# A change to a kernel

A Trainium2 kernel in raw Bass. Each change is traced through the code before it is run; then its result is given, and at the end why.

## The inputs

The reference program's inputs, by name, type and shape:

~~~text
x: float32 [4, 512, 128]
ctx_1024: float32 [4, 32, 128]
mask_Bx1xSxS2_ik1: int32 [4, 1, 512, 32]
g_xattn: float32 [4]
g_ffn: float32 [4]
L0_xattn_Wq: float32 [128, 128]
L0_xattn_bq: float32 [128]
L0_xattn_Wk: float32 [128, 128]
L0_xattn_bk: float32 [128]
L0_xattn_Wv: float32 [128, 128]
L0_xattn_bv: float32 [128]
L0_xattn_Wo: float32 [128, 128]
L0_xattn_bo: float32 [128]
L0_ffn_ln_scale: float32 [128]
L0_ffn_ln_bias: float32 [128]
L0_ffn_gate_w: float32 [8, 128]
L0_ffn_Wg: float32 [8, 128, 256]
L0_ffn_Wu: float32 [8, 128, 256]
L0_ffn_Wd: float32 [8, 256, 128]
L0_ffn_sWg: float32 [128, 256]
L0_ffn_sWu: float32 [128, 256]
L0_ffn_sWd: float32 [256, 128]
L1_xattn_ln1_g: float32 [128]
L1_xattn_ln1_b: float32 [128]
L1_xattn_ln2_g: float32 [128]
L1_xattn_ln2_b: float32 [128]
L1_xattn_Wq: float32 [128, 128]
L1_xattn_Wk: float32 [128, 128]
L1_xattn_Wv: float32 [128, 128]
L1_xattn_Wfc: float32 [128, 128]
L1_ffn_router_w: float32 [128, 8]
L1_ffn_w1: float32 [8, 128, 512]
L1_ffn_w2: float32 [8, 512, 128]
L1_ffn_bias: float32 [1, 1, 128]
L2_xattn_Wv: float32 [8, 8]
L2_xattn_Wk: float32 [8, 8]
L2_xattn_Wq: float32 [8, 8]
L2_xattn_Wout: float32 [128, 128]
L2_xattn_bout: float32 [128]
L2_ffn_router_w: float32 [8, 128]
L2_ffn_expert_bias: float32 [8]
L2_ffn_w1: float32 [8, 256, 128]
L2_ffn_w3: float32 [8, 256, 128]
L2_ffn_w2: float32 [8, 128, 256]
L2_ffn_sw1: float32 [2, 256, 128]
L2_ffn_sw3: float32 [2, 256, 128]
L2_ffn_sw2: float32 [2, 128, 256]
L3_xattn_Wq: float32 [128, 128]
L3_xattn_bq: float32 [128]
L3_xattn_Wv: float32 [128, 128]
L3_xattn_bv: float32 [128]
L3_ffn_Wr: float32 [128, 8]
L3_ffn_W1: float32 [8, 128, 512]
L3_ffn_b1: float32 [8, 512]
L3_ffn_W2: float32 [8, 512, 128]
L3_ffn_b2: float32 [8, 128]
~~~

## The kernel

This version passes the check below. Parts that the changes do not touch are left out, as marked.

~~~python
import concourse.bass as bass
from concourse import mybir
from contextlib import ExitStack
F32 = mybir.dt.float32
BF16 = mybir.dt.bfloat16
I32 = mybir.dt.int32
U32 = mybir.dt.uint32
ALU = mybir.AluOpType
ACT = mybir.ActivationFunctionType
AX = mybir.AxisListType
P = 128
B, S, D, KEYS = 4, 512, 128, 32
TOK = B * S
# ... lines 14 to 20 left out
E = 8
EPS = 1e-5
LAYERS = 4
TOPK = [2, 2, 2, 1]
WIDE = 512
FC = [2, 4, 2, 4]
# ... lines 27 to 29 left out
ROW = P + 1
NOWHERE = 2 * TOK
TILES = [(k * TOK + E * (P - 1)) // P for k in TOPK]
TILES[1] = SEG * CAP // P
# ... lines 34 to 39 stand in the diff
        def sb(name, shape, dt=F32):
            return ctx.enter_context(nc.sbuf_tensor(name, shape, dt))
        def sem(name):
            return ctx.enter_context(nc.semaphore(name))
        x = sb("x", [P, NTILE, D])
        ctx_sb = sb("ctx_sb", [P, D])
        ctxn = sb("ctxn", [P, D])
# ... lines 47 to 53 left out
        blockw = sb("blockw", [P, 3, P])
        tg = sb("tg", [P, 8])
        brow = sb("brow", [P, P])
        w1 = [sb("w1_0", [P, E + 1, WIDE]), sb("w1_1", [P, E, WIDE]), sb("w1_2", [P, E + 2, WIDE])]
# ... lines 58 to 64 stand in the diff
        vblk = sb("vblk", [P, B, NC, VW])
        v3 = sb("v3", [KEYS, B, D])
        xn = sb("xn", [P, GT, D])
        xT = sb("xT", [P, S])
# ... lines 69 to 73 left out
        xn2 = sb("xn2", [P, GT, D])
# ... lines 75 to 87 left out
        topi = sb("topi", [P, GT, 8], U32)
# ... lines 89 to 95 left out
        pos = sb("pos", [P, NTILE, 2], U32)
# ... lines 97 to 106 left out
        valid = sb("valid", [P, MAXT])
# ... lines 108 to 111 left out
        pad_r = sb("pad_r", [1, E], I32)
        gat = sb("gat", [P, 2, S])
        hsh = sb("hsh", [P, 4, S])
        xg = sb("xg", [P, RING, ROW])
# ... lines 116 to 124 stand in the diff
        before = sb("before", [P, P], BF16)
        onesb = sb("onesb", [P, P], BF16)
        ones = sb("ones", [1, P])
        minus_half = sb("minus_half", [P, 2 * GT])
# ... lines 129 to 135 left out
        seg_at = sb("seg_at", [P, TILES[1]])
        zeros = sb("zeros", [P, ROW])
        bank = [ctx.enter_context(nc.psum_tensor(f"bank{i}", [P, 512], F32)) for i in range(8)]
        slots = nc.dram_tensor("slots", [E * REGION, ROW], F32, kind="Internal").ap()
        slots1 = nc.dram_tensor("slots1", [SEG * CAP, ROW], F32, kind="Internal").ap()
        result = nc.dram_tensor("result", [2 * TOK, D], F32, kind="Internal").ap()
        C = {n: cols[:, i:i + 1] for i, n in enumerate(
            ["bq0", "bk0", "ln1_g", "ln1_b", "ln2_g", "ln2_b", "ffn_g", "ffn_b", "bq3", "bv3"])}
        router = [cols[:, 10 + E * l:10 + E * (l + 1)] for l in range(LAYERS)]
        R = {n: i * P for i, n in enumerate(["bv0", "bo0", "bo2", "bv3", "ffn1"])}
# ... lines 146 to 151 left out
        SCALE = [HD ** -0.5, HD ** -0.5, D ** -0.5, 1.0]
# ... lines 153 to 159 left out
        ld_w = [sem(f"ld_w{l}") for l in range(LAYERS)]
# ... lines 161 to 164 left out
        names = [
            "c_stat", "c_root", "c_norm", "c_t", "c_T", "c_k", "c_kT", "c_v", "c_blk",
            "a_stat", "a_root", "r_stat", "r_root", "stat2", "root2", "p_self",
            "a_sc", "a_sc2", "a_xt", "a_xT", "a_q", "a_qT", "a_s", "a_sub", "a_exp", "a_pt", "a_pT", "a_pv", "a_o",
            "a_ot", "a_oT", "a_pr", "a_x", "x_done",
# ... lines 170 to 176 stand in the diff
        filled = [sem(f"filled{q}") for q in range(RING)]
        put = [sem(f"put{q}") for q in range(RING)]
        back = [sem(f"back{g}") for g in range(NG)]
# ... lines 180 to 186 stand in the diff
            return 16 * sum(len(range(q, TILES[i], n)) for i in range(l))
        def g_at(l, g):
            return l * NG + g
        def n_at(l, n):
            return l * NTILE + n
        PERIOD = [GT, GT, GT, 3]
        AT = [dict(context=-4, combine=-8, stats=-8, scale=-7, tokens=-6, queries=-5,
                   next_context=20, stats_r=9, scale_r=10, stats2=10, tokens_r=11, scale2=11, tokens_r2=12, logits=12, pick=13,
                   ranks=13, place=14, scatter=14),
              dict(combine=-8, stats=-8, scale=-7, stats2=-6, scale2=-5, tokens=-4, queries=-3,
                   next_context=20, stats_r=9, scale_r=10, tokens_r=11, logits=11, pick=12, ranks=12, place=13, scatter=13),
              dict(combine=-8, stats=-8, scale=-7, tokens=-6, queries=-5,
                   next_context=20, stats_r=9, scale_r=10, tokens_r=11, logits=11, pick=12, ranks=12, place=13, scatter=13),
              dict(combine=-8, stats=-8, scale=-7, tokens=-6, queries=-5,
                   stats_r=5, scale_r=6, tokens_r=7, logits=8, pick=8, ranks=9, place=9, scatter=10)]
# ... lines 202 to 207 left out
        def last_step(l):
            return max(AT[l]["place"], AT[l]["scatter"] + 3) + PERIOD[l] * (NG - 1)
        def walk(l, tile, pieces, part=None):
            for s in range(min(AT[l].values()), last_step(l) + 1):
# ... lines 212 to 216 left out
                if part is not None and FIRST_PART[l] <= s < FIRST_PART[l] + len(shared_parts(l)):
                    part(l, *shared_parts(l)[s - FIRST_PART[l]])
        def rest_of_parts(l, part, between=None):
# ... lines 220 to 222 left out
            if between is not None:
# ... lines 224 to 226 left out
        def numbers(engine, table, start, n, top):
            return nc.values_load_multi_w_load_instructions(
                table[0:1, bass.ds(start, n) if not isinstance(start, int) else slice(start, start + n)],
                engines=[engine], min_val=0, max_val=top,
                skip_runtime_bounds_check_because="the table's entries are clamped when it is made")[1]
        def steps(eng, tiles, step, engine=None):
            def experts_of(first, k, n):
                if engine is None:
                    return {}
                if engine[1] == 1:
# ... lines 237 to 252 stand in the diff
        block = ctx.enter_context(nc.Block())
        @block.sync
        def _(sp):
            x_rows = x_d.rearrange("(t p) d -> p t d", p=P)
            sp.dma_start(ctx_sb[:], ctx_d).then_inc(ld_ctx, 16)
            sp.dma_start(x[:, 0:GT], x_rows[:, 0:GT]).then_inc(ld_x, 16)
            sp.dma_start(cols[:], cols_d).then_inc(ld_small, 16)
            sp.dma_start(attnw[:, 0:4], attnw_d[:, 0:4]).then_inc(ld_small, 16)
            sp.dma_start(rows[:], rows_d.to_broadcast([P, 5 * P + 16])).then_inc(ld_small, 16)
            sp.dma_start(x[:, GT:], x_rows[:, GT:]).then_inc(ld_more_x, 16)
            sp.dma_start(mask_i, mask_d).then_inc(ld_mask, 16)
            sp.dma_start(attnw[:, 4:], attnw_d[:, 4:]).then_inc(ld_attn, 16)
            sp.dma_start(w1[0][:], w1_d[0]).then_inc(ld_w[0], 16)
            sp.dma_start(w2[0][:, 0:(E + 1) * 2], w2_d[0]).then_inc(ld_w[0], 16)
            sp.wait_ge(const, 1)
            sp.dma_start(slots1.rearrange("(t p) d -> p t d", p=P),
                         zeros[:].unsqueeze(1).to_broadcast([P, SEG * CAP // P, ROW])).then_inc(zero_done, 16)
            for h in range(HEADS):
                sp.dma_start(small[h * HD:(h + 1) * HD], small_d).then_inc(ld_heads, 16)
            for l in (1, 2):
                sp.dma_start(w1[l][:], w1_d[l]).then_inc(ld_w[l], 16)
                sp.dma_start(w2[l][:], w2_d[l]).then_inc(ld_w[l], 16)
            for l in range(LAYERS):
                src = slots1 if l == 1 else slots
                if l != 1:
                    npad = sum(1 for i in range(l + 1) if i != 1)
                    sp.wait_ge(Z["m_pad"], npad)
                    for r in numbers(mybir.EngineType.SP, pad_r, 0, E, E * REGION - P):
                        sp.dma_start(slots[bass.ds(r, P), :], zeros[:]).then_inc(padded, 16)
                    sp.wait_ge(padded, 16 * E * npad)
                else:
                    sp.wait_ge(zero_done, 16)
                sp.wait_ge(scat[l], 16 * TOPK[l] * NTILE)
                sp.wait_ge(Z["m_tab"], l + 1)
                base = tile_base(l)
                def load(s, k, q, r):
                    if k >= RING:
                        sp.wait_ge(Z["t_x"], s + (base - RING + 1))
                        sp.wait_ge(Z["t_id"], s + (base - RING + 1))
                    sp.dma_start(xg[:, q, :], src[bass.ds(r, P), :]).then_inc(filled[q], 16)
                def starts(first, n):
                    if l == 1:
                        return [(first + i) * P for i in range(n)]
                    return numbers(mybir.EngineType.SP, tab_r, first, n, E * REGION - P)
                n = TILES[l]
                turns = n // RING - 1
                for s, r in enumerate(starts(0, RING)):
                    load(s, s, s, r)
                with sp.Fori(0, turns) as turn:
                    for k, r in enumerate(starts(turn * RING + RING, RING)):
                        load(turn * RING + (RING + k), RING, k, r)
                s = RING * (turns + 1)
# ... lines 305 to 307 left out
                for q in range(RING):
                    sp.wait_ge(put[q], ring_base(l + 1, q))
                for g in range(NG):
                    for k in range(TOPK[l]):
                        r0 = k * TOK + g * S
                        sp.dma_start(pay[:, k, g * GT:(g + 1) * GT, 0:D],
                                     result[r0:r0 + S, :].rearrange("(t p) d -> p t d", p=P)).then_inc(back[g], 16)
                if l == 0:
# ... lines 316 to 322 stand in the diff
                sp.dma_start(out_d[g * S:(g + 1) * S, :].rearrange("(t p) d -> p t d", p=P),
                             x[:, g * GT:(g + 1) * GT]).then_inc(out_done, 16)
            sp.wait_ge(out_done, 16 * NG)
        @block.gpsimd
        def _(pool):
            pool.memset(zeros[:], 0.0).then_inc(const, 1)
            pool.memset(ident[:], 0.0)
# ... lines 330 to 345 left out
            pool.iota(pay[:, :, :, D], [[TOK, 2], [P, NTILE]], base=0, channel_multiplier=1, allow_small_or_imprecise_dtypes=True)
            pool.drain()
            pool.affine_select(out=ident[:], in_=ident[:], compare_op=ALU.not_equal, fill=1.0, base=0,
# ... lines 349 to 371 left out
            def roots(i, lo, hi, done):
                pool.tensor_scalar(shift[i][:, lo:hi], mv[i][:, lo:hi, 0], -1.0, None, ALU.mult)
                own(pool.tensor_scalar(rstd[i][:, lo:hi], mv[i][:, lo:hi, 1], EPS, None, ALU.add))
                own(pool.tensor_tensor(rstd[i][:, lo:hi], rstd[i][:, lo:hi], minus_half[:, lo:hi], ALU.pow))
                pool.tensor_tensor(shift[i][:, lo:hi], shift[i][:, lo:hi], rstd[i][:, lo:hi],
                                   ALU.mult).then_inc(done, 1)
# ... lines 378 to 392 left out
            def scatter_rows(k, half):
                def scatter(l, g):
                    if k >= TOPK[l]:
                        return
                    pool.wait_ge(Z["r_pos"], g_at(l, g) + 1)
                    if k == 1:
                        pool.wait_ge(Z["r_rows"], g_at(l, g) + 1)
                    if l == 1 and g == 0 and k == half == 0:
                        pool.wait_ge(zero_done, 16)
                    for t in range(g * GT + half * GT // 2, g * GT + (half + 1) * GT // 2):
                        pool.indirect_dma_start(
                            out=(slots1 if l == 1 else slots)[:, :],
                            out_offset=bass.IndirectOffsetOnAxis(ap=pos[:, t, k:k + 1], axis=0),
                            in_=pay[:, k, t, :], in_offset=None,
                            bounds_check=(SEG * CAP if l == 1 else E * REGION) - 1, oob_is_err=False).then_inc(scat[l], 16)
                return scatter
# ... lines 409 to 411 left out
            for l in range(LAYERS):
                at = AT[l]
                walk(l, lambda l, s: None, [
                    (at["stats"], GROUPS, root),
                    (at["context"] if l == 0 else 0, (0,) if l == 0 else (), context),
                    (at["stats_r"], GROUPS, root_routed),
                    *([(at["stats2"], GROUPS, root2)] if l < 2 else []),
# ... lines 419 to 437 stand in the diff
            def context(l, g=0):
                src = ctxTn if l == 1 else ctxT
                out = bank[5]
                if l == 0:
                    pe.wait_ge(ld_ctx, 16)
                    pe.transpose(out[:, 0:P], ctx_sb[:], ident[:])
                    pe.wait_ge(Z["c_norm"], 1)
                    pe.transpose(out[:, P:2 * P], ctxn[:], ident[:]).then_inc(Z["c_t"], 1)
# ... lines 446 to 468 left out
            def transpose_tokens(l, g):
# ... lines 470 to 473 left out
                for t in range(GT):
                    last = pe.transpose(bank[0][:, t * P:(t + 1) * P], xn[:, t, :], ident[:])
# ... lines 476 to 481 left out
            def tile(l, s):
                if l == 3:
                    return
                if 0 <= s - 1 < NTILE:
# ... lines 486 to 490 left out
                    for c in range(NC):
                        last = pe.transpose(bank[4][:, c * P:(c + 1) * P], pt[:, c, :], ident[:])
# ... lines 493 to 503 left out
                if 0 <= s - 4 < NTILE:
# ... lines 505 to 508 left out
                    pe.transpose(bank[5][:, 0:P], o[:, n % 2, :], ident[:]).then_inc(Z["a_ot"], 1)
# ... lines 510 to 561 left out
            def transpose_routed2(l, g):
                pe.wait_ge(Z["r_sc2"], g + 1)
                pe.wait_ge(Z["r_xT"], g_at(l, g) + 1)
                for t in range(GT):
                    last = pe.transpose(bank[1][:, t * P:(t + 1) * P], xn2[:, t, :], ident[:])
# ... lines 567 to 582 left out
            def ranks(l, g):
# ... lines 584 to 587 left out
                def add(out, w, counts, n, start=False, stop=False):
                    if l == 1:
                        return pe.matmul(out, w[:], counts.to_broadcast([P, n, 2, E]), start=start, stop=stop)
                    for k in range(TOPK[l]):
                        last = pe.matmul(out, w[:], counts[:, :, k:k + 1, :].to_broadcast([P, n, 2, E]),
                                         start=start and k == 0, stop=stop and k == TOPK[l] - 1)
                    return last
                pe.matmul(out, onesb[:], row_base[l == 1][:].unsqueeze(1).to_broadcast([P, GT, 2, E]), start=True, stop=False)
                for u in range(g):
                    add(out, onesb, gsum[:, u:u + 1], GT)
                for t in range(GT - 1):
                    add(out[:, t + 1:], onesb, picks[:, g, t:t + 1], GT - 1 - t)
                last = add(out, before, picks[:, g], GT, stop=True)
                if g == NG - 1:
                    total = bank[BANK_R[l][2]][:, GT * SEG:(GT + 1) * SEG].rearrange("p (t k e) -> p t k e", t=1, k=2)
                    for u in range(g):
                        add(total, onesb, gsum[:, u:u + 1], 1, start=u == 0)
                    for t in range(GT):
                        last = add(total, onesb, picks[:, g, t:t + 1], 1, stop=t == GT - 1)
                last.then_inc(Z["r_rank"], 1)
            def spread_tables(l):
                if l == 1:
                    return
                n = TILES[l]
# ... lines 612 to 614 left out
            def shared(l, g, i):
                n = 2 * (NG * grown(NSH, l) + NSH[l] * g) + i
                if i < 2 * NSH[l]:
                    j, c = i // 2, i % 2
                    if g == 0 and i == 0:
                        pe.wait_ge(ld_w[l], 32)
# ... lines 621 to 623 left out
                    pe.matmul(bank[2 + c][:], w1[l][:, E + j, c * P:(c + 1) * P], xfT[:, g * S:(g + 1) * S],
                              start=True, stop=True)
                    pe.matmul(bank[4 + c][:], w1[l][:, E + j, (2 + c) * P:(3 + c) * P], xfT[:, g * S:(g + 1) * S],
# ... lines 627 to 634 left out
                    for c in range(i):
                        last = pe.matmul(bank[6 + g % 2][:, t * P:(t + 1) * P], hsh[:, c, t * P:(t + 1) * P],
                                         w2[l][:, E * 2 + c, :], start=c == 0, stop=c == i - 1)
                last.then_inc(Z["s_y"], 1)
# ... lines 639 to 645 stand in the diff
                    pe.wait_ge(filled[q], (s + (RING - q)) * (16 // RING) + ring_base(l, q))
# ... lines 647 to 686 stand in the diff
            for l in range(LAYERS):
                three = GROUPS if l == 3 else ()
                at = AT[l]
                walk(l, tile, [
# ... lines 691 to 699 left out
                pe.wait_ge(ld_w[l], 16 * (4 if l == 3 else 2))
                rest_of_parts(l, shared, spread_tables)
                pe.wait_ge(Z["m_tab"], l + 1)
                experts(l)
        @block.scalar
        def _(act):
            def context(l, g=0):
                src = bank[5]
                if l == 0:
# ... lines 709 to 711 left out
                    act.copy(ctxT[:], src[:, 0:P])
                    act.activation(ctxTn[:], src[:, P:2 * P], ACT.Identity, bias=C["ln1_b"],
                                       scale=C["ln1_g"])
                    act.drain()
                    for i, keys in enumerate((ctxT, ctxTn)):
                        for b in range(B):
                            last = act.copy(ctxR[:, i, b], keys[:, b * KEYS:(b + 1) * KEYS].unsqueeze(1)
                                            .to_broadcast([P, HC, KEYS]))
                    last.then_inc(Z["c_T"], 1)
                act.wait_ge(Z["c_k"], l + 1)
                if l in (0, 3):
                    act.activation(kT[:], src[:, 0:P], ACT.Identity,
                                   bias=C["bk0" if l == 0 else "bv3"]).then_inc(Z["c_kT"], 1)
                else:
                    act.copy(kT[:], src[:, 0:P]).then_inc(Z["c_kT"], 1)
            def next_context(l, g):
                context(l + 1)
            def scale(dst, src, i, lo, done):
                for t in range(GT):
                    last = act.activation(dst(t), src(t), ACT.Identity, bias=shift[i][:, lo + t:lo + t + 1],
# ... lines 732 to 741 left out
            def scale_routed(l, g):
                act.wait_ge(Z["r_root"], g_at(l, g) + 1)
                scale(lambda t: pay[:, 0, g * GT + t, 0:D], lambda t: x[:, g * GT + t, :], 0, GT, Z["r_sc"])
            def scale_routed2(l, g):
# ... lines 746 to 748 left out
                scale(lambda t: xn2[:, t, :], lambda t: pay[:, 0, g * GT + t, 0:D], 1, GT, Z["r_sc2"])
            def copy_tokens(l, g):
# ... lines 751 to 753 left out
                if l == 1:
                    act.activation(xT[:], bank[0][:], ACT.Identity, bias=C["ln2_b"], scale=C["ln2_g"]).then_inc(Z["a_xT"], 1)
                else:
                    act.copy(xT[:], bank[0][:]).then_inc(Z["a_xT"], 1)
            def copy_queries(l, g):
                act.wait_ge(Z["a_q"], g_at(l, g) + 1)
                if l in (0, 3):
                    act.activation(qT[:, g % 2], bank[0][:], ACT.Identity,
                                   bias=C["bq0" if l == 0 else "bq3"]).then_inc(Z["a_qT"], 1)
                else:
                    act.copy(qT[:, g % 2], bank[0][:]).then_inc(Z["a_qT"], 1)
            def tile(l, s):
                if l == 3:
                    return
                if 0 <= s - 1 < NTILE:
# ... lines 769 to 772 left out
                    act.copy(probT[:, n % 2].rearrange("p c n -> p (c n)"), bank[4][:]).then_inc(Z["a_pT"], 1)
                if 0 <= s - 4 < NTILE:
# ... lines 775 to 778 left out
                    act.copy(oT[:, n % 2, :], bank[5][:, 0:P]).then_inc(Z["a_oT"], 1)
# ... lines 780 to 785 left out
            def copy3(l, g):
                act.wait_ge(Z["a_pt"], n_at(3, g) + 1)
                act.wait_ge(Z["a_pr"], n_at(3, g))
                act.copy(probT[0:KEYS, 0].rearrange("p t n -> p (t n)"), bank[4][0:KEYS, :]).then_inc(Z["a_pT"], 1)
            def copy_routed(l, g):
                act.wait_ge(Z["r_xt"], g_at(l, g) + 1)
                act.copy(xfT[:, g * S:(g + 1) * S], bank[1][:]).then_inc(Z["r_xT"], 1)
                if TOPK[l] == 2:
                    act.wait_ge(Z["r_sc"], g_at(l, g) + 1)
                    act.copy(pay[:, 1, g * GT:(g + 1) * GT, 0:D],
                             pay[:, 0, g * GT:(g + 1) * GT, 0:D]).then_inc(Z["r_rows"], 1)
            def copy_routed2(l, g):
# ... lines 798 to 800 left out
                act.activation(xnT[:], bank[1][:], ACT.Identity, bias=C["ffn_b"], scale=C["ffn_g"]).then_inc(Z["r_xT2"], 1)
# ... lines 802 to 804 left out
            def shared(l, g, i):
                if i < 2 * NSH[l]:
                    n, c = 2 * (NG * grown(NSH, l) + NSH[l] * g) + i, i % 2
                    act.wait_ge(Z["s_h"], n + 1)
                    if n >= 2:
                        act.wait_ge(Z["s_act"], n - 1)
# ... lines 811 to 854 stand in the diff
                walk(l, tile, [
                    (at["context"] if l == 0 else 0, (0,) if l == 0 else (), context),
                    (at["next_context"] if l < 3 else 0, (0,) if l < 3 else (), next_context),
# ... lines 858 to 862 left out
                    (at["scale_r"], GROUPS, scale_routed),
                    (at["tokens_r"], GROUPS, copy_routed),
                    *([(at["scale2"], GROUPS, scale_routed2),
# ... lines 866 to 871 stand in the diff
            dve.wait_ge(const, 2)
            def statistics(i, src, lo, done):
                dve.drain()
# ... lines 875 to 890 left out
            def stats2(l, g):
                if g_at(l, g):
                    dve.wait_ge(Z["root2"], g_at(l, g))
                if l == 0:
                    dve.wait_ge(Z["r_sc"], g + 1)
                    statistics(1, lambda t: pay[:, 0, g * GT + t, 0:D], GT, Z["stat2"])
# ... lines 897 to 899 left out
            def prepare(l, g):
                dve.wait_ge(ld_mask, 16)
                dve.tensor_scalar(maskT[:], mask_i, 0.0, -1e20, ALU.is_equal, ALU.mult)
                dve.wait_ge(tg_done, 1)
                dve.tensor_scalar(brow[:], rows[:, R["ffn1"]:R["ffn1"] + P], tg[:, 5:6], None, ALU.mult)
            def context(l, g=0):
                if l == 0:
# ... lines 907 to 911 left out
                    dve.tensor_scalar(ctxn[:], ctx_sb[:], mv[0][:, GT, 0:1], rstd[0][:, GT:GT + 1], ALU.subtract,
                                      ALU.mult).then_inc(Z["c_norm"], 1)
                    dve.tensor_copy(vblk[:, :, :, HC * HD:VW].rearrange("p b c j -> p (b c) j"),
                                    chunkmask[:].unsqueeze(1).to_broadcast([P, B * NC, HC]))
                if l == 2:
                    dve.wait_ge(ld_heads, 16 * HEADS)
                    for i in range(3):
                        last = dve.tensor_tensor(blockw[:, i, :].rearrange("p (h e) -> p h e", h=HEADS),
                                                 small[:, i, :].unsqueeze(1).to_broadcast([P, HEADS, HD]),
                                                 headmask[:].unsqueeze(2).to_broadcast([P, HEADS, HD]), ALU.mult)
                    last.then_inc(blk_done, 1)
                if l < 3:
                    dve.wait_ge(Z["c_kT"], l + 1)
                    for b in range(B):
                        dve.tensor_tensor(kblk[:, b],
                                          kT[:, b * KEYS:(b + 1) * KEYS].unsqueeze(1).to_broadcast([P, HEADS, KEYS]),
                                          headmask[:].unsqueeze(2).to_broadcast([P, HEADS, KEYS]), ALU.mult)
                    dve.wait_ge(Z["c_v"], l + 1)
                    for b in range(B):
                        last = dve.tensor_tensor(
                            vblk[:, b, :, 0:HC * HD].rearrange("p c (j d) -> p c j d", j=HC),
                            bank[6][:, b * P:(b + 1) * P].rearrange("p (c j d) -> p c j d", c=NC, j=HC),
                            chunkmask[:].unsqueeze(1).unsqueeze(3).to_broadcast([P, NC, HC, HD]), ALU.mult)
# ... lines 935 to 941 left out
            def tile(l, s):
                if l == 3:
                    return
                if 0 <= s - 6 < NTILE:
                    dve.wait_ge(Z["a_pr"], n_at(l, s - 6) + 1)
                    dve.scalar_tensor_tensor(x[:, s - 6, :], bank[7][:, 0:P], tg[:, l:l + 1], x[:, s - 6, :],
                                             ALU.mult, ALU.add).then_inc(Z["a_x"], 1)
# ... lines 949 to 961 left out
                if norm:
                    if M >= 2:
                        dve.wait_ge(Z["a_ot"], M - 1)
                    dve.tensor_tensor(o[:, p, :].rearrange("p (c j d) -> p c j d", c=NC, j=HC),
                                      pv[:, :, 0:HC * HD].rearrange("p c (j d) -> p c j d", j=HC),
                                      rinv[:, p, :].rearrange("p (c j) -> p c j", c=NC).unsqueeze(3)
                                      .to_broadcast([P, NC, HC, HD]), ALU.mult).then_inc(Z["a_o"], 1)
# ... lines 969 to 981 left out
            def norm3(l, g):
# ... lines 983 to 987 left out
                dve.tensor_tensor(prob[:, 0, 0:GT, :], prob[:, 0, 0:GT, :],
                                  rinv[:, 1, 0:GT].unsqueeze(2).to_broadcast([P, GT, KEYS]),
                                  ALU.mult).then_inc(Z["a_o"], 1)
            def into_x3(l, g):
                dve.wait_ge(Z["a_pr"], n_at(3, g) + 1)
                xs = x[:, g * GT:(g + 1) * GT].rearrange("p t d -> p (t d)")
                dve.scalar_tensor_tensor(xs, bank[6][:], tg[:, 3:4], xs, ALU.mult, ALU.add).then_inc(Z["a_x"], 1)
# ... lines 995 to 1006 left out
            def place_rows(l, g):
# ... lines 1008 to 1016 left out
                with nc.allow_low_precision(reason="counts up to 4, and whole numbers below 2 ** 24"):
# ... lines 1018 to 1020 left out
                    dve.tensor_reduce(pos[:, g * GT:(g + 1) * GT, :], place[:], AX.X, ALU.add).then_inc(Z["r_pos"], 1)
            def weights(l):
# ... lines 1023 to 1046 left out
                dve.tensor_scalar(wts[:], wts[:], tg[:, 4 + l:5 + l], None, ALU.mult)
            def tables(l):
                dve.tensor_tensor(ex[:], top[:], top[:, :, 0:1].to_broadcast([P, NTILE, 8]),
                                  ALU.subtract).then_inc(Z["r_top"], 1)
                if l == 1:
                    dve.tensor_copy(count[:], bank[1][:, GT * SEG:(GT + 1) * SEG])
                    dve.drain()
                    n = TILES[1]
                    dve.tensor_tensor(valid[:, 0:n].rearrange("p (e k j) -> p e k j", e=E, k=2),
                                      count[:].rearrange("p (k e) -> p e k", k=2).unsqueeze(3).to_broadcast([P, E, 2, CAP // P]),
                                      seg_at[:].rearrange("p (e k j) -> p e k j", e=E, k=2), ALU.is_gt)
                    dve.drain()
                    dve.tensor_scalar(away[:, 0:n], valid[:, 0:n], -float(NOWHERE), float(NOWHERE), ALU.mult,
                                      ALU.add).then_inc(Z["m_tab"], 1)
                    dve.drain()
                    return
                n = TILES[l]
# ... lines 1064 to 1066 left out
                dve.tensor_tensor(pad_f[:], cnt, region0[:], ALU.add)
                dve.tensor_tensor(cmp1[:], cnt.unsqueeze(2).to_broadcast([P, E, NTILE]),
                                  slot128[:].unsqueeze(1).to_broadcast([P, E, NTILE]), ALU.is_gt)
                dve.drain()
                dve.tensor_copy(pad_r[:], pad_f[0:1, :]).then_inc(Z["m_pad"], 1)
                dve.tensor_reduce(ntil[:], cmp1[:], AX.X, ALU.add)
                dve.drain()
                dve.tensor_tensor(cmp2[:], upper[:], ntil[:].unsqueeze(1).to_broadcast([P, E, E]), ALU.mult)
                dve.drain()
                dve.tensor_reduce(cum[:], cmp2[:], AX.X, ALU.add)
# ... lines 1077 to 1081 left out
                dve.tensor_reduce(te[:], ge_in[:], AX.X, ALU.add)
                dve.tensor_tensor(tw[:], ge_in[:], ntil[:], ALU.mult)
                dve.drain()
                dve.tensor_reduce(tb[:], tw[:], AX.X, ALU.add)
# ... lines 1086 to 1089 left out
                dve.tensor_tensor(tw[:], ge_ex[:], cnt, ALU.mult)
                dve.drain()
                dve.tensor_scalar(tb[:], tb[:], float(NTILE - 1), None, ALU.min)
                dve.tensor_reduce(tn[:], tw[:], AX.X, ALU.add)
                dve.drain()
                dve.scalar_tensor_tensor(tb[:], tn[:], 0.0, tb[:], ALU.is_gt, ALU.mult)
                dve.drain()
                dve.scalar_tensor_tensor(start[:], te[:], float(REGION // P), tb[:], ALU.mult, ALU.add)
                dve.scalar_tensor_tensor(fill[:], tb[:], -float(P), tn[:], ALU.mult, ALU.add)
                dve.drain()
                dve.tensor_scalar(diagonals[:, 0, 0:n], ident[:, 0:n], te[:], None, ALU.mult)
                dve.tensor_scalar(diagonals[:, 1, 0:n], ident[:, 0:n], start[:], None, ALU.mult)
                dve.tensor_scalar(diagonals[:, 2, 0:n], ident[:, 0:n], fill[:], float(P), ALU.mult,
# ... lines 1103 to 1106 left out
                dve.tensor_scalar(tab_r[:, 0:n], spread[0:1, 1], float(P), None, ALU.mult)
                dve.tensor_scalar(valid[:, 0:n], spread[:, 2], part[:], None, ALU.is_gt).then_inc(Z["m_tab"], 1)
                dve.drain()
                dve.tensor_scalar(away[:, 0:n], valid[:, 0:n], -float(NOWHERE), float(NOWHERE), ALU.mult, ALU.add)
                dve.drain()
            def shared(l, g, i):
                m = (0 if l == 0 else NG) + g
                if i < 2 * NSH[l]:
# ... lines 1115 to 1118 left out
                    dve.tensor_tensor(hsh[:, i, :], gat[:, c, :], bank[4 + c][:], ALU.mult).then_inc(Z["s_act"], 1)
                    return
                dve.wait_ge(Z["s_y"], m + 1)
                xs = x[:, g * GT:(g + 1) * GT].rearrange("p t d -> p (t d)")
                dve.scalar_tensor_tensor(xs, bank[6 + g % 2][:], tg[:, 4 + l:5 + l], xs, ALU.mult,
                                         ALU.add).then_inc(Z["s_x"], 1)
# ... lines 1125 to 1178 stand in the diff
                for k in range(TOPK[l]):
                    for t in range(g * GT, (g + 1) * GT):
                        last = dve.scalar_tensor_tensor(x[:, t, :], pay[:, k, t, 0:D], wts[:, t, k:k + 1], x[:, t, :],
                                                        ALU.mult, ALU.add)
                    dve.drain()
                if l == 1:
                    xs = x[:, g * GT:(g + 1) * GT]
                    dve.tensor_tensor(xs, xs, brow[:].unsqueeze(1).to_broadcast([P, GT, D]), ALU.add)
# ... lines 1187 to 1191 left out
            for l in range(LAYERS):
# ... lines 1193 to 1205 left out
                if l == 3:
                    dve.wait_ge(ld_w[3], 16 * 4)
# ... lines 1208 to 1212 left out
def kernel(**inputs):
# ... lines 1214 to 1218 left out
    def columns(*names):
        return [a[n].reshape(P, 1) for n in names]
    def wide(*parts):
        return c(np.concatenate(parts, axis=2).transpose(1, 0, 2))
    def tall(w):
        e, f, d = w.shape
        return c(w.reshape(e, f // P, P, d).transpose(2, 0, 1, 3).reshape(P, e * (f // P), d))
    def stack(*ws):
        return np.concatenate([w if w.ndim == 3 else w[None] for w in ws], axis=0)
    cols = c(np.concatenate(columns("L0_xattn_bq", "L0_xattn_bk", "L1_xattn_ln1_g", "L1_xattn_ln1_b", "L1_xattn_ln2_g",
                                    "L1_xattn_ln2_b", "L0_ffn_ln_scale", "L0_ffn_ln_bias", "L3_xattn_bq", "L3_xattn_bv")
                            + [a["L0_ffn_gate_w"].T, a["L1_ffn_router_w"], a["L2_ffn_router_w"].T, a["L3_ffn_Wr"]], axis=1))
    rows = c(np.concatenate([a["L0_xattn_bv"], a["L0_xattn_bo"], a["L2_xattn_bout"], a["L3_xattn_bv"],
                             a["L1_ffn_bias"].reshape(-1), a["L2_ffn_expert_bias"], a["g_xattn"], a["g_ffn"]])[None])
    attnw = c(np.stack([a["L0_xattn_Wq"].T, a["L0_xattn_Wk"].T, a["L0_xattn_Wv"].T, a["L0_xattn_Wo"].T,
                        a["L1_xattn_Wq"], a["L1_xattn_Wk"], a["L1_xattn_Wv"], a["L1_xattn_Wfc"],
                        a["L2_xattn_Wout"].T, a["L3_xattn_Wq"], a["L3_xattn_Wv"]], axis=1))
    small = c(np.stack([a["L2_xattn_Wq"].T, a["L2_xattn_Wk"].T, a["L2_xattn_Wv"].T], axis=1))
    T = lambda w: w.transpose(0, 2, 1)
    w1 = [wide(stack(a["L0_ffn_Wg"], a["L0_ffn_sWg"]), stack(a["L0_ffn_Wu"], a["L0_ffn_sWu"])),
          wide(a["L1_ffn_w1"]),
          wide(stack(T(a["L2_ffn_w1"]), T(a["L2_ffn_sw1"])), stack(T(a["L2_ffn_w3"]), T(a["L2_ffn_sw3"]))),
          wide(a["L3_ffn_W1"])]
    w2 = [tall(stack(a["L0_ffn_Wd"], a["L0_ffn_sWd"])), tall(a["L1_ffn_w2"]),
          tall(stack(T(a["L2_ffn_w2"]), T(a["L2_ffn_sw2"]))), tall(a["L3_ffn_W2"])]
# ... lines 1244 to 1250 stand in the diff
    out = nc.dram_tensor("out_0", (TOK, D), F32, kind="ExternalOutput").ap()
    flamingo(nc, h["x"], h["ctx"], h["mask"], h["cols"], h["rows"], h["attnw"], h["small"],
             [h[f"w1_{l}"] for l in range(LAYERS)], [h[f"w2_{l}"] for l in range(LAYERS)], h["b1"], h["b2"], out)
    got = run_bass_kernel_spmd(nc, [{f"in_{n}": v for n, v in arrays.items()}], core_ids=[0])
    return got.results[0]["out_0"].reshape(B, S, D)
~~~

## The check

Each version is built for the chip and then run in the instruction-level simulator with its race detector on. The run must end, and the outputs must be finite and agree with the reference within bounds. A version can fail by a data race, a semaphore race, a deadlock, NaN or inf, wrong values, a read of memory that it has not written, or a refusal by the build. The simulator fills memory that was never written with NaN and refuses most reads of bytes that still belong to an earlier tile.

## Change 1, to the kernel above

~~~diff
--- before.py
+++ after.py
@@ -34,6 +34,7 @@
 MAXT = max(TILES)
 RING = 4
 TURN = 2 * RING
+HEAD = RING + 2
 def flamingo(nc, x_d, ctx_d, mask_d, cols_d, rows_d, attnw_d, small_d, w1_d, w2_d, b1_d, b2_d, out_d):
     ctx = ExitStack()
     with ctx:
@@ -58,7 +59,7 @@
         w2 = [sb("w2_0", [P, E * 4, D]), sb("w2_1", [P, E * 4, D]), sb("w2_2", [P, (E + 2) * 2, D])]
         w1.append(w1[0])
         w2.append(w2[0])
-        b1 = w1[1][:].rearrange("p e n -> p (e n)")
+        b1 = sb("b1", [P, E * WIDE // P])
         b2 = w2[1][:, 0:E].rearrange("p c n -> p (c n)")
         kT = sb("kT", [P, P])
         kblk = sb("kblk", [P, B, HEADS, KEYS])
@@ -116,9 +117,9 @@
         xgT = xnT[:, 0:2 * P].rearrange("p (b n) -> p b n", b=2)
         hid = hsh[:, 0:2]
         pre = hsh[:, 2:4]
-        hidT = gat[:].rearrange("p b (c n) -> p b c n", c=4)
+        wide = gat[:]
         ysb = xn2
-        row = sb("row", [P, RING], U32)
+        row = sb("row", [P, TURN], U32)
         ident = sb("ident", [P, P])
         headmask = sb("headmask", [P, HEADS])
         chunkmask = sb("chunkmask", [P, HC])
@@ -170,7 +171,7 @@
             "r_sc", "r_rows", "r_sc2", "r_xt", "r_xT", "r_xt2", "r_xT2", "r_lg", "r_top", "r_ex", "r_pick", "r_rank", "r_pos",
             "m_pad", "m_diag", "m_row", "m_tab",
             "s_h", "s_gate", "s_act", "s_y", "s_x",
-            "t_x", "t_xT", "t_h", "t_pre", "t_hid", "t_ht", "t_hT", "t_y", "t_ysb", "t_id", "t_go"]
+            "t_x", "t_xT", "t_w", "t_h", "t_pre", "t_hid", "t_y", "t_ysb", "t_id", "t_go"]
         Z = {n: sem(n) for n in names}
         scat = [sem(f"scat{l}") for l in range(LAYERS)]
         padded = sem("padded")
@@ -180,7 +181,7 @@
         out_done = sem("out_done")
         def grown(per_layer, l):
             return sum(per_layer[:l])
-        PRE = [TILES[0], 0, TILES[2], TILES[3]]
+        PRE = [TILES[0], 0, TILES[2], 0]
         def tile_base(l, counts=TILES):
             return grown(counts, l)
         def ring_base(l, q, n=RING):
@@ -237,16 +238,16 @@
                     return {k + i: (first + i) // RING if isinstance(first, int) else first + (k + i) // RING
                             for i in range(n)}
                 return dict(zip(range(k, k + n), numbers(engine[0], tab_e, first, n, E - 1)))
-            turns = (tiles - 1 - RING) // TURN
-            e = experts_of(0, 0, RING)
-            for s in range(RING):
+            turns = (tiles - HEAD) // TURN
+            e = experts_of(0, 0, HEAD)
+            for s in range(HEAD):
                 step(s, s, e)
             with eng.Fori(0, turns) as turn:
-                first = turn * (TURN // RING) if engine is not None and engine[1] == 1 else turn * TURN + (RING - 2)
-                e = experts_of(first, RING - 2, TURN + 2)
-                for k in range(RING, RING + TURN):
+                first = turn * (TURN // RING) if engine is not None and engine[1] == 1 else turn * TURN + (HEAD - 2)
+                e = experts_of(first, HEAD - 2, TURN + 2)
+                for k in range(HEAD, HEAD + TURN):
                     step(turn * TURN + k, k, e, True)
-            s = RING + turns * TURN
+            s = HEAD + turns * TURN
             e = experts_of(s - 2, s - 2, tiles - s + 2)
             for s in range(s, tiles + 2):
                 step(s, s, e)
@@ -316,7 +317,7 @@
                     sp.dma_start(w1[3][:, 0:E], w1_d[3]).then_inc(ld_w[3], 16)
                     sp.dma_start(w2[3][:, 0:4 * E], w2_d[3]).then_inc(ld_w[3], 16)
                 if l == 1:
-                    sp.dma_start(b1, b1_d.to_broadcast([P, E * WIDE])).then_inc(ld_w[3], 16)
+                    sp.dma_start(b1[:], b1_d).then_inc(ld_w[3], 16)
                     sp.dma_start(b2, b2_d.to_broadcast([P, E * D])).then_inc(ld_w[3], 16)
             for g in range(NG):
                 sp.wait_ge(Z["x_done"], g + 1)
@@ -419,19 +420,20 @@
                     *[(at["scatter"] + 2 * k + half, GROUPS, scatter_rows(k, half))
                       for k in range(TOPK[l]) for half in range(2)]])
                 base = tile_base(l)
-                def scatter(s, q):
+                def scatter(s, i):
+                    q = i % RING
                     pool.wait_ge(Z["t_ysb"], s + (base + 1))
                     pool.wait_ge(Z["t_id"], s + (base + 1))
                     pool.sem_inc(Z["t_go"], 1)
                     pool.indirect_dma_start(
-                        out=result[:, :], out_offset=bass.IndirectOffsetOnAxis(ap=row[:, q:q + 1], axis=0),
+                        out=result[:, :], out_offset=bass.IndirectOffsetOnAxis(ap=row[:, i:i + 1], axis=0),
                         in_=ysb[:, q, :], in_offset=None,
                         bounds_check=2 * TOK - 1, oob_is_err=False).then_inc(put[q], 16)
-                with pool.Fori(0, TILES[l] // RING) as turn:
-                    for q in range(RING):
-                        scatter(turn * RING + q, q)
-                for s in range(TILES[l] // RING * RING, TILES[l]):
-                    scatter(s, s % RING)
+                with pool.Fori(0, TILES[l] // TURN) as turn:
+                    for i in range(TURN):
+                        scatter(turn * TURN + i, i)
+                for s in range(TILES[l] // TURN * TURN, TILES[l]):
+                    scatter(s, s % TURN)
         @block.tensor
         def _(pe):
             pe.wait_ge(const, 2)
@@ -639,7 +641,6 @@
             def experts(l):
                 base = tile_base(l)
                 nf = FC[l]
-                w1f = w1[l][:].rearrange("p e n -> p (e n)")
                 w2f = w2[l][:].rearrange("p c n -> p (c n)")
                 def transpose_x(s, k):
                     q = k % RING
@@ -647,40 +648,32 @@
                     if k >= 2:
                         pe.wait_ge(Z["t_xT"], s + (base - 1))
                     pe.transpose(bank[k % 2][:, 0:P], xg[:, q, 0:D], ident[:]).then_inc(Z["t_x"], 1)
-                def first(s, k, e):
+                def first(s, k):
+                    p = k % 2
                     pe.wait_ge(Z["t_xT"], s + (base + 1))
+                    pe.wait_ge(Z["t_w"], s + (base + 1))
                     if k >= 2:
-                        pe.wait_ge(Z["t_hid"] if l != 3 else Z["t_pre"],
-                                   s + (base - 1) if l != 3 else s + (tile_base(3, PRE) - 1))
-                    pe.matmul(bank[2 + k % 2][:], xgT[:, k % 2, :], w1f[:, bass.ds(e * WIDE, WIDE)],
-                              start=True, stop=True).then_inc(Z["t_h"], 1)
-                def transpose_h(s, k):
+                        pe.wait_ge(Z["t_hid"], s + (base - 1))
+                    for c in range(WIDE // P):
+                        last = pe.matmul(bank[2 + p][:, c * P:(c + 1) * P], wide[:, p, c * P:(c + 1) * P], xgT[:, p, :],
+                                         start=True, stop=True)
+                    last.then_inc(Z["t_h"], 1)
+                def second(s, k, e):
+                    pe.wait_ge(Z["t_hid"], s + (base + 1))
                     if l == 1 and k == 0:
                         pe.wait_ge(Z["c_blk"], l + 2)
-                    pe.wait_ge(Z["t_hid"], s + (base + 1))
-                    if k >= 2:
-                        pe.wait_ge(Z["t_hT"], s + (base - 1))
-                    for c in range(nf):
-                        last = pe.transpose(bank[4 + k % 2][:, c * P:(c + 1) * P], hid[:, k % 2, c * P:(c + 1) * P],
-                                            ident[:])
-                    last.then_inc(Z["t_ht"], 1)
-                def second(s, k, e):
-                    pe.wait_ge(Z["t_hT"], s + (base + 1))
                     if k >= 2:
                         pe.wait_ge(Z["t_ysb"], s + (base - 1))
                     for c in range(nf):
-                        last = pe.matmul(bank[6 + k % 2][:, 0:D], hidT[:, k % 2, c, :],
+                        last = pe.matmul(bank[6 + k % 2][:, 0:D], hid[:, k % 2, c * P:(c + 1) * P],
                                          w2f[:, bass.ds(e * (nf * D) + c * D, D)], start=c == 0, stop=c == nf - 1)
                     last.then_inc(Z["t_y"], 1)
                 n = TILES[l]
-                transpose_x(0, 0)
                 def step(s, k, e, full=False):
+                    if full or 0 <= k - 1 < n:
+                        first(s - 1, k - 1)
                     if full or k < n:
-                        first(s, k, e[k])
-                    if full or k + 1 < n:
-                        transpose_x(s + 1, k + 1)
-                    if full or 0 <= k - 1 < n:
-                        transpose_h(s - 1, k - 1)
+                        transpose_x(s, k)
                     if full or 0 <= k - 2 < n:
                         second(s - 2, k - 2, e[k - 2])
                 steps(pe, n, step, (mybir.EngineType.PE, l))
@@ -811,44 +804,36 @@
                     act.activation(gat[:, c, :], bank[2 + c][:], ACT.Silu).then_inc(Z["s_gate"], 1)
             def experts(l):
                 base = tile_base(l)
-                pbase = tile_base(l, PRE)
+                nf = FC[l]
                 def copy_x(s, k):
                     act.wait_ge(Z["t_x"], s + (base + 1))
                     if k >= 2:
                         act.wait_ge(Z["t_h"], s + (base - 1))
                     act.copy(xgT[:, k % 2, :], bank[k % 2][:, 0:P]).then_inc(Z["t_xT"], 1)
-                def function(s, k):
+                def function(s, k, e):
                     p = k % 2
+                    act.wait_ge(Z["t_h"], s + (base + 1))
                     if l in (0, 2):
-                        act.wait_ge(Z["t_h"], s + (base + 1))
                         if k >= 2:
                             act.wait_ge(Z["t_hid"], s + (base - 1))
                         act.activation(pre[:, p, 0:256], bank[2 + p][:, 0:256], ACT.Silu).then_inc(Z["t_pre"], 1)
                         return
                     if k >= 2:
-                        act.wait_ge(Z["t_ht"], s + (base - 1))
+                        act.wait_ge(Z["t_y"], s + (base - 1))
                     if l == 1:
-                        act.wait_ge(Z["t_h"], s + (base + 1))
                         act.activation(hid[:, p, :], bank[2 + p][:], ACT.Gelu_apprx_tanh).then_inc(Z["t_hid"], 1)
-                    else:
-                        act.wait_ge(Z["t_pre"], s + (pbase + 1))
-                        act.activation(hid[:, p, :], pre[:, p, :], ACT.Gelu).then_inc(Z["t_hid"], 1)
-                def copy_h(s, k):
-                    p = k % 2
-                    act.wait_ge(Z["t_ht"], s + (base + 1))
-                    if k >= 2:
-                        act.wait_ge(Z["t_y"], s + (base - 1))
-                    act.copy(hidT[:, p].rearrange("p c n -> p (c n)"), bank[4 + p][:]).then_inc(Z["t_hT"], 1)
+                        return
+                    for c in range(nf):
+                        last = act.activation(hid[:, p, c * P:(c + 1) * P], bank[2 + p][:, c * P:(c + 1) * P], ACT.Gelu,
+                                              bias=b1[:, bass.ds(e * nf + c, 1)])
+                    last.then_inc(Z["t_hid"], 1)
                 n = TILES[l]
-                copy_x(0, 0)
                 def step(s, k, e, full=False):
-                    if full or k + 1 < n:
-                        copy_x(s + 1, k + 1)
-                    if l == 3 and (full or 0 <= k - 1 < n):
-                        copy_h(s - 1, k - 1)
                     if full or k < n:
-                        function(s, k)
-                steps(act, n, step)
+                        copy_x(s, k)
+                    if full or 0 <= k - 1 < n:
+                        function(s - 1, k - 1, e.get(k - 1))
+                steps(act, n, step, (mybir.EngineType.Activation, l) if l == 3 else None)
             for l in range(LAYERS):
                 three = GROUPS if l == 3 else ()
                 at = AT[l]
@@ -866,6 +851,9 @@
                        (at["tokens_r2"], GROUPS, copy_routed2)] if l == 0 else [])], shared)
                 exp_logits(l)
                 rest_of_parts(l, shared)
+                if l == 3:
+                    act.wait_ge(Z["m_tab"], l + 1)
+                    act.wait_ge(ld_w[3], 16 * 4)
                 experts(l)
         @block.vector
         def _(dve):
@@ -1125,54 +1113,44 @@
             def experts(l):
                 base = tile_base(l)
                 pbase = tile_base(l, PRE)
-                nf = FC[l]
+                w1f = w1[l][:].rearrange("p e n -> p (e n)")
                 n = TILES[l]
                 def ids(s, k):
-                    q = k % RING
+                    q, i = k % RING, k % TURN
                     dve.wait_ge(filled[q], (s + (RING - q)) * (16 // RING) + ring_base(l, q))
-                    if k >= RING:
-                        dve.wait_ge(put[q], (s - q) * (16 // RING) + ring_base(l, q))
-                    dve.scalar_tensor_tensor(row[:, q:q + 1], xg[:, q, D:D + 1], valid[:, bass.ds(s, 1)],
+                    dve.scalar_tensor_tensor(row[:, i:i + 1], xg[:, q, D:D + 1], valid[:, bass.ds(s, 1)],
                                              away[:, bass.ds(s, 1)], ALU.mult, ALU.add).then_inc(Z["t_id"], 1)
+                def stage(s, k, e):
+                    if k >= 2:
+                        dve.wait_ge(Z["t_h"], s + (base - 1))
+                    dve.tensor_scalar(wide[:, k % 2, :], w1f[:, bass.ds(e * WIDE, WIDE)], 1.0, None,
+                                      ALU.mult).then_inc(Z["t_w"], 1)
                 def gate_up(s, k):
                     p = k % 2
                     dve.wait_ge(Z["t_pre"], s + (pbase + 1))
                     if k >= 2:
-                        dve.wait_ge(Z["t_ht"], s + (base - 1))
+                        dve.wait_ge(Z["t_y"], s + (base - 1))
                     dve.tensor_tensor(hid[:, p, 0:256], pre[:, p, 0:256], bank[2 + p][:, 256:512], ALU.mult).then_inc(Z["t_hid"], 1)
-                def bias(s, k, e):
-                    p = k % 2
-                    dve.wait_ge(Z["t_h"], s + (base + 1))
-                    if k >= 2:
-                        dve.wait_ge(Z["t_hid"], s + (base - 1))
-                    dve.tensor_tensor(pre[:, p, :], bank[2 + p][:], b1[:, bass.ds(e * WIDE, WIDE)], ALU.add).then_inc(Z["t_pre"], 1)
-                def copy_h(s, k):
-                    p = k % 2
-                    dve.wait_ge(Z["t_ht"], s + (base + 1))
-                    if k >= 2:
-                        dve.wait_ge(Z["t_y"], s + (base - 1))
-                    dve.tensor_copy(hidT[:, p, 0:nf].rearrange("p c n -> p (c n)"), bank[4 + p][:, 0:nf * P]).then_inc(Z["t_hT"], 1)
                 def copy_y(s, k, e):
                     p, q = k % 2, k % RING
                     dve.wait_ge(Z["t_y"], s + (base + 1))
+                    if k >= RING:
+                        dve.wait_ge(put[q], (s - q) * (16 // RING) + ring_base(l, q))
                     if l == 3:
                         dve.tensor_tensor(ysb[:, q, :], bank[6 + p][:, 0:D], b2[:, bass.ds(e * D, D)], ALU.add).then_inc(Z["t_ysb"], 1)
                     else:
                         dve.tensor_copy(ysb[:, q, :], bank[6 + p][:, 0:D]).then_inc(Z["t_ysb"], 1)
                 def step(s, k, e, full=False):
-                    if l == 3 and (full or k < n):
-                        bias(s, k, e[k])
-                    if l != 3 and (full or 0 <= k - 1 < n):
-                        copy_h(s - 1, k - 1)
-                    if l in (0, 2) and (full or k < n):
-                        gate_up(s, k)
                     if full or k < n:
+                        stage(s, k, e[k])
                         ids(s, k)
+                    if l in (0, 2) and (full or 0 <= k - 1 < n):
+                        gate_up(s - 1, k - 1)
                     if full or 0 <= k - 2 < n:
                         copy_y(s - 2, k - 2, e.get(k - 2))
                     if k == 0:
                         weights(l)
-                steps(dve, n, step, (mybir.EngineType.DVE, l) if l == 3 else None)
+                steps(dve, n, step, (mybir.EngineType.DVE, l))
             def combine(l, g):
                 dve.wait_ge(back[g], 16 * sum(TOPK[:l + 1]))
                 dve.drain()
@@ -1244,7 +1222,7 @@
     arrays = {"x": c(a["x"].reshape(TOK, D)), "ctx": c(a["ctx_1024"].reshape(B * KEYS, D)),
               "mask": c(a["mask_Bx1xSxS2_ik1"].reshape(TOK, KEYS).T), "cols": cols, "rows": rows, "attnw": attnw,
               "small": small, **{f"w1_{l}": w1[l] for l in range(LAYERS)}, **{f"w2_{l}": w2[l] for l in range(LAYERS)},
-              "b1": c(a["L3_ffn_b1"].reshape(1, -1)), "b2": c(a["L3_ffn_b2"].reshape(1, -1))}
+              "b1": c(a["L3_ffn_b1"].reshape(-1, P).T), "b2": c(a["L3_ffn_b2"].reshape(1, -1))}
     nc = bacc.Bacc("TRN2", target_bir_lowering=False, num_devices=1)
     h = {n: nc.dram_tensor(f"in_{n}", v.shape, mybir.dt.from_np(v.dtype), kind="ExternalInput").ap()
          for n, v in arrays.items()}
~~~

### Trace

1. Hunks in order.
- `HEAD = RING + 2` = 6.
- `b1` leaves `w1[1]` for its own `[P, 32]` buffer.
- `hidT` goes; `wide = gat[:]`, `[P, 2, 512]`. `row` grows from 4 to 8 columns.
- Semaphores `t_ht`, `t_hT` go; `t_w` is new. `PRE[3]` becomes 0.
- `steps` peels 6 steps instead of 4.
- The `b1` DMA drops its broadcast.
- Pool scatter is unrolled by 8 and indexes `row` by `i`, `ysb` by `i % RING`.
- PE: `first` runs four matmuls from `wide` and `xgT` into bank 2+p; `transpose_h` goes; `second` reads `hid`.
- ACT: `function` runs one step later, `copy_h` goes, the bias moves here for layer 3, and waits on `m_tab` and `ld_w[3]` are added.
- DVE: `stage` copies `w1f` into `wide`; `bias` and `copy_h` go; the `put` wait moves from `ids` to `copy_y`. The host reshapes `b1`.

2. Layout. `first` contracts D: `wide[:, p, c*P:(c+1)*P]` is [D, 128 features] and `xgT` is [D, 128 tokens], so bank 2+p holds features by tokens, 4 x 128 fp32 = 512, one bank. Layers 0 and 2 have gate in chunks 0 and 1, up in 2 and 3; `gate_up` multiplies 0:256 by 256:512. `second` uses `hid` chunks as the stationary operand with nf = 2 or 4. Four `start=True` matmuls share a bank, but each is a complete group; the Trainium skill's PSUM page says the flag clears bits and not data. Values stand.

3. `b1`: host (8*512) reshaped to (32, 128) and transposed gives column e*4+c, feature on partition. `bias=b1[:, bass.ds(e * nf + c, 1)]` with nf = 4 matches. ACT waits `ld_w[3]` at 64, from four DMAs (w1, w2, b1, b2). Closed.

4. Loop counts. TILES = 39, 32, 39, 23. Turns = 33//8 = 4, 26//8 = 3, 4, 17//8 = 2. The largest s in the loop is 37, 29, 37, 21, all below n. Tails start at 38, 30, 38, 22. The loop's `e` covers keys 4 to 13 and needs k-2 to k for k = 6..13. For layer 1, expert = turn*2 + k//4, equal to s//4 with s = 8*turn + k. Closed.

5. Can the pipeline deadlock? Step s on PE: `first(s-1)`, `transpose_x(s)`, `second(s-2)`. ACT: `copy_x(s)`, `function(s-1)`. DVE: `stage(s)`, `ids(s)`, `gate_up(s-1)`, `copy_y(s-2)`. At s = 2: `stage(2)` waits `t_h` base+1 = `first(0)`, PE step 1, which needs `stage(0)` and `copy_x(0)`. `function(1)` needs `first(1)`, PE step 2. `second(0)` needs `hid(0)`, made at step 1. `copy_y(0)` needs `second(0)`. At s = 10, `copy_y(8)` waits `put[0]` for scatters 0 and 4, already free to run. The last step, n+1, has only `second(n-1)` and `copy_y(n-1)`. No cycle.

6. Reuse. `pre` p: ACT waits `t_hid` base+s-1, so `gate_up(s-2)` has read it. `hid` p: waits on `t_y` base+s-1, so `second(s-2)` has finished. Bank 2+p: PE waits `t_hid` base+s-1. In layers 0 and 2 ACT reads the bank, then DVE after `t_pre`, so two engines do not meet in it. `wide` p: `stage(s)` waits `t_h` of `first(s-2)`. Closed.

7. `row` with the `put` wait gone from `ids`: `ids(8)` rewrites column 0, last read by scatter 0. `copy_y(4)`, DVE step 6, waited `put[0]` >= (4-0)*4 + base = 16 + base, which is scatter 0 complete. In general `copy_y(s-4)` precedes `ids(s)` and covers scatter s-8. Two scatters on one `put[q]` cannot overlap either, as scatter s needs `t_ysb(s)`, produced after that wait. Closed.

8. `wide` across layers: `gat` is written by ACT in `shared`. ACT has waited the last `t_h` of the previous experts loop in `function(n-1)`, so PE reads are over. DVE's own reads of `gat` raise `s_act`, which PE's `shared` waits before `s_y`, and DVE waits that `s_y` before `stage(0)`. Closed.

9. Bank 6 at `second(0)` in layer 1: PE still waits `c_blk` 3, and `t_hid` depends on `t_h`, hence `t_w`, hence on DVE work issued after its earlier reads. Closed.

10. Moved read: who orders DVE's read of `w1f` after the weight DMA? The bytes come from `sp.dma_start(w1[l][:], w1_d[l]).then_inc(ld_w[l], 16)`. Before, only PE read `w1`, its expert matmuls behind `pe.wait_ge(ld_w[l], 16 * (4 if l == 3 else 2))`. The new reader is `dve.tensor_scalar(wide[:, k % 2, :], w1f[:, bass.ds(e * WIDE, WIDE)], ...)`, which waits only `t_h`, and only for k >= 2.

11. By layer. Layer 3: printed `dve.wait_ge(ld_w[3], 16 * 4)`. Layer 0: DVE `shared` waits `s_y`, and PE's `shared` did `pe.wait_ge(ld_w[l], 32)` before producing it, so the order is transitive. Layer 2 likewise: `w1_2` has E + 2 experts, two of them shared.

12. Layer 1: `w1_1` holds E experts only, so there are no shared matmuls and no `s_y` on its weights. DVE reaches `stage(0)` after `tables(1)`, whose PE input is `r_rank` counts, produced in `walk`. PE's wait on `ld_w[1]` comes after `walk`, and `spread_tables(1)` returns at once. So `stage(0)`, with k = 0 and e = 0, reads `w1[1][:, 0, :]` with no path from `ld_w[1]`. `stage(1)` does the same.

13. Could another path carry it? SP issues the `w1[1]` load before the layer-0 `xg` loads, and DVE saw `filled` from those. The DMA page says completion is not FIFO per issuing engine; its example is a later k = 1 DMA, whose full count says nothing about the other 15 engines of an earlier k = 16 DMA. SP's printed lines never wait `ld_w[1]`, and ACT's new wait is only for layer 3. The DVE driver lines 1193 to 1205 and 1208 to 1212 are left out and could hold a wait; the printed one is guarded by `if l == 3`, and the old DVE code had no read of `w1[1]` in layer 1 to need one.

14. Register loads on DVE for layers 0 and 2: `tab_e` is made by DVE's `tables`, which ends in drains, and layer 3 used the same load. ACT waits `m_tab` 4 first. Closed.

15. Weighing. Values, loop counts, slots and banks hold. The one open access is the layer-1 `stage(0)` and `stage(1)` read of `w1[1]` against its load. By layer 1 the data would long have landed, so no NaN is expected; the missing order is present on every schedule and is what a race detector reports. Forecast: a data race in SBUF on `w1_1`, between the SP load and the DVE copy. The remaining chance lies in an unprinted wait.

Verdict before the run: it fails with a data race (chance of passing: 24 in 100).

### Result

The version passed the check.

## Why change 1 passed

A near version failed with a data race:

~~~text
RaceCondition: Single-core race (core 0)
WRITE(xn2) without proper synchronization with prior op READ(xn2) that updates put2 to 32, but this WRITE only waited on put2 >= 16. The prior op is SDMA packets on SWDGE queue 0 (qPoolDynamic) engines 0,1,2,3,4,5,6,7,8,9,10,11,12,13,14,15 (#38 on engine 0).
Prior Instruction I-1060 :  PL DMACopy out=[dt.float32@result_set:[[128, 4096], [1, 128]]] in=[dt.float32@xn2_set+256:[[512, 128], [1, 128]], dt.uint32@row_set+6:[[8, 128], [1, 1]], R[Pool_val_4095_1058]] queue=qPoolDynamic mode=Copy oob_is_err=False cce_op=AluOpType.bypass single_packet=False ant_dge_precooked=False  update:S[put2]+=16
[cut]
~~~

From that version to this one:

~~~diff
--- before.py
+++ after.py
@@ -35,4 +35,5 @@
 RING = 4
 TURN = 2 * RING
+HEAD = RING + 2
 def flamingo(nc, x_d, ctx_d, mask_d, cols_d, rows_d, attnw_d, small_d, w1_d, w2_d, b1_d, b2_d, out_d):
     ctx = ExitStack()
@@ -238,14 +239,14 @@
                             for i in range(n)}
                 return dict(zip(range(k, k + n), numbers(engine[0], tab_e, first, n, E - 1)))
-            turns = (tiles - 1 - RING) // TURN
-            e = experts_of(0, 0, RING)
-            for s in range(RING):
+            turns = (tiles - HEAD) // TURN
+            e = experts_of(0, 0, HEAD)
+            for s in range(HEAD):
                 step(s, s, e)
             with eng.Fori(0, turns) as turn:
-                first = turn * (TURN // RING) if engine is not None and engine[1] == 1 else turn * TURN + (RING - 2)
-                e = experts_of(first, RING - 2, TURN + 2)
-                for k in range(RING, RING + TURN):
+                first = turn * (TURN // RING) if engine is not None and engine[1] == 1 else turn * TURN + (HEAD - 2)
+                e = experts_of(first, HEAD - 2, TURN + 2)
+                for k in range(HEAD, HEAD + TURN):
                     step(turn * TURN + k, k, e, True)
-            s = RING + turns * TURN
+            s = HEAD + turns * TURN
             e = experts_of(s - 2, s - 2, tiles - s + 2)
             for s in range(s, tiles + 2):
@@ -851,4 +852,7 @@
                 exp_logits(l)
                 rest_of_parts(l, shared)
+                if l == 3:
+                    act.wait_ge(Z["m_tab"], l + 1)
+                    act.wait_ge(ld_w[3], 16 * 4)
                 experts(l)
         @block.vector
~~~

The place most easily broken is the reuse of a `ysb` slot. `copy_y` writes `ysb[:, q, :]` while the scatter four tiles earlier may still be reading it, and its only guard is `dve.wait_ge(put[q], (s - q) * (16 // RING) + ring_base(l, q))` under `if k >= RING`. That `k` is the unrolled index, not the tile.

`steps` calls `copy_y(s - 2, k - 2, ...)`. With `HEAD = RING + 2`, the loop's `k` runs 6 to 13, so `k - 2` runs 4 to 11 and every trip waits.

The near version peels `RING` steps. Its `k` runs 4 to 11, so `k - 2` is 2 and 3 on the first two steps of every turn and the wait is skipped. On the second turn that is tiles 10 and 11.

The message fits tile 10. Scatter 6 reads `xn2_set+256` (slot 2) and `row_set+6`, and takes `put2` to 32. The write had only the wait of `copy_y(6)`, (6 - 2) * 4 = 16. The message prints only the scatter, so `copy_y(10)` as the writer is likely, though the numbers agree.

The deciding rule comes from the message: a write must be ordered after its earlier reader has completed, here by a wait for the count that reader's DMA reaches. The DMA page agrees, since only the full increment shows completion.

On a chip. No chip run of this version is shown, and a pass in the simulator leaves that open.

The trace in hindsight. Steps 12 and 15 went wrong. "With no path from `ld_w[1]`" and "present on every schedule" were stated as found, while step 13 itself noted that driver lines are left out. The print shows that DVE has no visible wait on `ld_w[1]` before the layer 1 read of `w1[1]`. The clean run makes an ordering likely, but does not show which. That supported an open question, not a certain race. Step 10's "Before, only PE read `w1`" is true of the weights only: in layer 3 the old DVE `bias` read `b1`, which was then a view of `w1[1]`.

Step 7 reached a true conclusion by assumption. "In general `copy_y(s-4)` precedes `ids(s)` and covers scatter s-8" needs the guard `if k >= RING` to hold on every loop trip. Step 4 listed keys 4 to 13 but never put `k - 2` = 4 to 11 against that guard, and no step examined the rewrite of `ysb` itself. The new line `HEAD = RING + 2` and the call with `k - 2` would have shown why the peel grew.

Step 4's figure of 32 tiles for layer 1 rests on `SEG * CAP // P`, whose values are not printed.

To carry over. When a slot wait moves into a stage called with `k - 2` and is guarded by `k >= RING`, check the smallest lagged index in the rolled loop against the guard; the peel must cover ring depth plus lag.
